# A change to a kernel

A Trainium2 kernel in raw Bass. Each change is traced through the code before it is run; then its result is given, and at the end why.

## The inputs

The reference program's inputs, by name, type and shape:

~~~text
x: float32 [384, 1024]
src: int32 [12672]
dst: int32 [12672]
edge_type_5: int32 [12672]
L0_gnn_edge_type_weights: float32 [4]
L0_gnn_wq: float32 [1024, 1024]
L0_gnn_bq: float32 [1024]
L0_gnn_wk: float32 [1024, 1024]
L0_gnn_bk: float32 [1024]
L0_gnn_wv: float32 [1024, 1024]
L0_gnn_bv: float32 [1024]
L0_gnn_wiq: float32 [1024, 1024]
L0_gnn_biq: float32 [1024]
L0_gnn_wik: float32 [1024, 1024]
L0_gnn_bik: float32 [1024]
L0_gnn_wiv: float32 [1024, 1024]
L0_gnn_biv: float32 [1024]
L0_gnn_wo: float32 [1024, 1024]
L0_gnn_bo: float32 [1024]
L0_ffn_W1: float32 [4096, 1024]
L0_ffn_b1: float32 [4096]
L0_ffn_W2: float32 [1024, 4096]
L0_ffn_b2: float32 [1024]
~~~

## The kernel

This version passes the check below. Parts that the changes do not touch are left out, as marked.

~~~python
from contextlib import ExitStack
import concourse.bass as bass
from concourse import mybir
F32 = mybir.dt.float32
F32R = mybir.dt.float32r
BF16 = mybir.dt.bfloat16
F16 = mybir.dt.float16
I32 = mybir.dt.int32
ALU = mybir.AluOpType
ACT = mybir.ActivationFunctionType
AX = mybir.AxisListType
P = 128
N = 384
NT = N // P
D = 1024
KO = D // P
HD = 64
PAIRS = D // (2 * HD)
F = 4 * D
FT = F // P
# ... lines 21 to 34 stand in the diff
BANK_PROJ, BANK_SCORE, BANK_TURN, BANK_PV = 0, 3, 5, 7
BANK_MASK = 3
BANK_HID, BANK_Y = 0, 2
# ... lines 38 to 41 left out
def wait(eng, sem, value):
    if not (isinstance(value, int) and value <= 0):
        eng.wait_ge(sem, value)
def gnn_ffn_kernel(nc, x, edge_rows, edge_cols, edge_w, w_slabs, biases, bo, ffn_slabs, b1, b2, out):
    ctx = ExitStack()
    early, edges, pairs = ExitStack(), ExitStack(), ExitStack()
    late = ExitStack()
    with ctx:
        def sb(name, shape, dt, scope=ctx):
            return scope.enter_context(nc.sbuf_tensor(name, shape, dt))
        def sem(name):
            return ctx.enter_context(nc.semaphore(name))
        xs = sb("xs", [P, NT, D], F32)
        raw = sb("raw", [P, 3, D], F32)
        w_hi = sb("w_hi", [P, 3, D], F32R)
        w_lo = sb("w_lo", [P, 3, D], F32R)
# ... lines 58 to 63 left out
        ident = sb("ident", [P, P], F32)
# ... lines 65 to 69 left out
        gsum = sb("gsum", [P, 2], F32)
        thr = sb("thr", [P, 2], F32)
        hs = sb("hs", [P, 8], F32)
# ... lines 73 to 101 stand in the diff
        k2_hi = sb("k2_hi", [P, N], F32R, pairs)
        k2_lo = sb("k2_lo", [P, N], F32R, pairs)
        v2T = sb("v2T", [P, N], F32, pairs)
# ... lines 105 to 116 left out
        h2_hi = sb("h2_hi", [P, KO, N], F16, late)
        h2_lo = sb("h2_lo", [P, KO, N], F16, late)
        act = sb("act", [P, 2, N], F32, late)
        act_hi = sb("act_hi", [P, 2, N], F16, late)
        act_lo = sb("act_lo", [P, 2, N], F16, late)
# ... lines 122 to 136 stand in the diff
        pre = sem("pre")
        a_pre = sem("a_pre")
        w_hi_made, w_lo_made, slab_done = sem("w_hi_made"), sem("w_lo_made"), sem("slab_done")
        wo_lo_made = [sem(f"wo_lo_made{k}") for k in range(3, KO)]
        proj_hi_made, proj_lo_made = sem("proj_hi_made"), sem("proj_lo_made")
        ln_turned, ln_hi, ln_lo = sem("ln_turned"), sem("ln_hi"), sem("ln_lo")
# ... lines 143 to 152 stand in the diff
        turned_done, turn_hi, turn_lo = sem("turned_done"), sem("turn_hi"), sem("turn_lo")
        pv_done, pv_hi, pv_lo = sem("pv_done"), sem("pv_hi"), sem("pv_lo")
        gsum_made, gsum_all = sem("gsum_made"), sem("gsum_all")
# ... lines 156 to 158 left out
        b1_max, b1_all = sem("b1_max"), sem("b1_all")
        ffn_in = [[sem(f"ffn_in{m}{u}") for u in range(2)] for m in range(2)]
        sgn_made, tern_made = sem("sgn_made"), sem("tern_made")
        hid_done, relu_done = sem("hid_done"), sem("relu_done")
        act_hi_made, act_lo_made = sem("act_hi_made"), sem("act_lo_made")
# ... lines 164 to 173 stand in the diff
        def _(sp):
            sp.dma_start(ew[:], edge_w.partition_broadcast(P)).then_inc(ew_in, 16)
            for n in range(NT):
                sp.dma_start(xs[:, n], x[n * P:(n + 1) * P]).then_inc(x_in[n], 16)
            sp.dma_start(rows_i[:], edge_rows).then_inc(rows_in, 16)
            sp.dma_start(cols_i[:], edge_cols).then_inc(edges_in, 16)
            sp.dma_start(bias[:], biases).then_inc(const_in, 16)
            sp.wait_ge(key_made, 1)
# ... lines 182 to 200 stand in the diff
            def fetch_gamma(g, u):
                if isinstance(g, int) and g < 2:
                    sp.wait_ge(ln_turned, KO)
                else:
                    sp.wait_ge(gamma_done, g - 1)
                sp.dma_start(stream[:, 2 * u:2 * u + 2],
                             ffn_slabs[bass.ds(g * 2, 2)].rearrange("t p c -> p t c")).then_inc(gamma_in[u], 16)
            def iteration(i):
                fetch_gamma(i * 2, 0)
                fetch_slab(i * 3 + 3, 0)
                fetch_slab(i * 3 + 4, 1)
# ... lines 212 to 221 stand in the diff
            sp.wait_ge(slab_done, stage3)
            sp.dma_start(bor[:], bo.partition_broadcast(P)).then_inc(bo_in, 16)
            fetch_slab(stage3 + 5, 2)
            for k in (6, 7):
                sp.wait_ge(wo_lo_made[k - 6], 1)
                sp.dma_start(raw[:, k % 3], w_slabs[stage3 + k]).then_inc(raw_in[k % 3], 16)
            sp.dma_start(b2r[:], b2.partition_broadcast(P)).then_inc(b2_in, 16)
            def fetch_ffn(t, u):
                for m in range(2):
                    if isinstance(t, int) and t < 2:
                        sp.wait_ge(gamma_done, FT)
                    else:
                        sp.wait_ge(tern_made, t * 2 + m - 3)
                    sp.dma_start(stream[:, 2 * m + u], ffn_slabs[t + m * FT]).then_inc(ffn_in[m][u], 16)
# ... lines 236 to 240 left out
            for k in Y_ORDER:
                n, c = Y_PARTS[k]
                sp.wait_ge(y_ready[k], 1)
                sp.dma_start(out[n * P:(n + 1) * P, c * 512:(c + 1) * 512],
                             xs[:, n, c * 512:(c + 1) * 512]).then_inc(out_done, 16)
            sp.wait_ge(out_done, 16 * len(Y_PARTS))
        @block.gpsimd
# ... lines 248 to 289 stand in the diff
                                ALU.subtract).then_inc(wo_lo_made[k - 3], 1)
            pool.wait_ge(bo_in, 16)
            pool.wait_ge(h_made, 2 * NT)
            for n in range(NT):
                g.tensor_tensor(xs[:, n], xs[:, n], bor[:], ALU.add).then_inc(bo_added, 1)
            pool.wait_ge(b2_in, 16)
            for n in range(NT):
                pool.wait_ge(h2_made[n], 2)
                g.tensor_tensor(xs[:, n], xs[:, n], b2r[:], ALU.add).then_inc(b2_added, 1)
            pool.wait_ge(b2_added, NT)
            for i, (n, c) in enumerate(Y_BY_POOL):
                at = slice(c * 512, (c + 1) * 512)
                pool.wait_ge(y_scaled, i + 1)
                g.tensor_tensor(xs[:, n, at], xs[:, n, at], raw[:, n, at],
                                ALU.add).then_inc(y_ready[Y_PARTS.index((n, c))], 1)
        @block.scalar
        def _(eng):
            a = nc.scalar
            count = [0]
            def step(ins):
                count[0] += 1
                ins.then_inc(a_pre, 1)
                eng.wait_ge(a_pre, count[0])
            eng.wait_ge(ew_in, 16)
            step(a.activation(ew_s[:, 0], ew[:], ACT.Abs))
            step(a.activation(ew_s[:, 1], ew_s[:, 0], ACT.Exp, scale=-1.0))
            step(a.activation(ew_s[:, 2], ew_s[:, 1], ACT.Ln, bias=1.0))
            step(a.activation(ew_s[:, 4], ew_s[:, 0], ACT.Sqrt))
            def root(k, tiles):
# ... lines 319 to 325 stand in the diff
                a.activation(w_hi[:, j], raw[:, j], ACT.Copy).then_inc(w_hi_made, 1)
            split_at(0, 0)
            split_at(0, 1)
            for ko in range(KO):
                eng.wait_ge(ln_turned, ko + 1)
                a.activation(hT_hi[:, ko], bank[ko][:, 0:N], ACT.Copy).then_inc(ln_hi, 1)
            split_at(0, 2)
            def magnitudes(g, u):
                eng.wait_ge(gamma_in[u], (g // 2 + 1) * 16 if isinstance(g, int) else g * 8 + 16 - 8 * u)
                flat = stream[:, 2 * u:2 * u + 2].rearrange("p a b -> p (a b)")
                a.activation(flat, flat, ACT.Abs,
                             accum_out=gacc[:, bass.ds(g, 1)]).then_inc(gamma_done, 1)
            eng.wait_ge(const_in, 32)
            def stage1(i):
                for j in range(3):
                    if not isinstance(i, int) or j:
                        split_at(i + (j + 2) // 3, (j + 2) % 3)
                    if j == 0 or j == 1 and not isinstance(i, int):
                        magnitudes(i * 2 + j, j)
                    eng.wait_ge(slab_done, i * 3 + j + 1)
                    a.activation(qkv_hi[j][:, bass.ds(i, 1), :], bank[BANK_PROJ + j][:, 0:N], ACT.Identity,
                                 bias=bias[:, j, bass.ds(i, 1)]).then_inc(proj_hi_made, 1)
# ... lines 348 to 351 left out
            def stage2(i, project, attend):
                p = i - 1
                s = (i + KO) * 3
                def split_out(k):
                    eng.wait_ge(raw_in[k % 3], (2 * PAIRS + k // 3) * 16 + 16)
                    eng.wait_ge(slab_done, stage3)
                    a.activation(wo_hi[:, k - 3], raw[:, k % 3], ACT.Copy).then_inc(w_hi_made, 1)
                def exp(k):
                    eng.wait_ge(max_neg, p * 6 + k + 1)
                    a.activation(probs[:, k], probs[:, k], ACT.Exp, bias=sm[:, 1, k:k + 1], scale=0.125,
                                 accum_out=sm[:, 2, k:k + 1]).then_inc(exped, 1)
                def turn(k):
                    n, h = k // 2, k % 2
                    eng.wait_ge(turned_done, p * 7 + k + 2)
# ... lines 366 to 434 left out
                if project:
                    split_at(i + KO + 1, 1)
                    magnitudes((i + KO) * 2, 0)
                if attend:
                    pv_out(1)
                if project:
# ... lines 441 to 447 stand in the diff
            def signs(t, u, m):
                eng.wait_ge(ffn_in[m][u], (t // 2 + 1) * 16 if isinstance(t, int) else t * 8 + 16 - 8 * u)
                wait(eng, tern_made, t * 2 + m - 3)
                a.activation(sgn[:, m, u], stream[:, 2 * m + u], ACT.Sign, bias=thr[:, m:m + 1]).then_inc(sgn_made, 1)
            def ln_high(n):
                for half in range(2):
                    eng.wait_ge(ln_turned, KO + 2 * n + half + 1)
                    a.activation(h2_hi[:, half * 4:half * 4 + 4, n * P:(n + 1) * P],
                                 bank[H_BANKS[n][half]][:].rearrange("p (a b) -> p a b", a=4), ACT.Copy,
                                 scale=H_SCALE).then_inc(ln_hi, 1)
            eng.wait_ge(gsum_all, 2)
# ... lines 459 to 467 left out
            def relu(t, u):
                eng.wait_ge(hid_done, t + 1)
                wait(eng, act_lo_made, t - 1)
                a.activation(act[:, u], bank[BANK_HID + u][:, 0:N], ACT.Relu, bias=b1s[:, bass.ds(t, 1)],
                             scale=hs[:, 4:5]).then_inc(relu_done, 1)
                eng.wait_ge(relu_done, t + 1)
                wait(eng, y_step, t - 1)
# ... lines 475 to 482 left out
            for k, (n, c) in enumerate(Y_PARTS):
                if (n, c) in Y_BY_POOL:
                    eng.wait_ge(y_done, k + 1)
                    a.activation(raw[:, n, c * 512:(c + 1) * 512], bank[BANK_Y + 2 * n + c][:], ACT.Copy,
                                 scale=hs[:, 5:6]).then_inc(y_scaled, 1)
        @block.vector
        def _(dve):
            v = nc.vector
            count = [0]
            def step(ins):
                count[0] += 1
# ... lines 494 to 514 stand in the diff
                step(v.reciprocal(ln_s[:, 2, tiles], ln_s[:, 1, tiles]))
                step(v.tensor_tensor(ln_s[:, 3, tiles], ln_s[:, 2, tiles], ln_s[:, 0, tiles], ALU.mult))
                step(v.scalar_tensor_tensor(out=ln_s[:, 4, tiles], in0=ln_s[:, 3, tiles], scalar=0.25,
                                            in1=ln_s[:, 1, tiles], op0=ALU.mult, op1=ALU.add))
                v.reciprocal(ln_s[:, 5, tiles], ln_s[:, 4, tiles]).then_inc(scale_made, 1)
                dve.wait_ge(scale_made, k + 1)
            def normalized(h, n, half, made):
                at = slice(half * D // 2, (half + 1) * D // 2)
                v.tensor_scalar(h[:, n, at], xs[:, n, at], mv[:, n, 0:1], ln_s[:, 5, n:n + 1], ALU.subtract,
                                ALU.mult).then_inc(made, 1)
            for n in range(NT):
# ... lines 526 to 528 left out
                for c in range(2):
                    step(v.bn_stats(stats[:, n, c], xs[:, n, c * 512:(c + 1) * 512]))
                ins = v.bn_aggr(mv[:, n], stats[:, n])
            step(ins)
            scales(0, slice(0, NT))
# ... lines 534 to 566 stand in the diff
                                ALU.subtract).then_inc(ln_lo, 1)
            def low_of(out_ap, i, j, b):
                dve.wait_ge(proj_hi_made, i * 3 + j + 1)
                return v.scalar_tensor_tensor(out=out_ap[0], in0=bank[BANK_PROJ + j][:, 0:N], scalar=b,
                                              in1=out_ap[1].bitcast(F32), op0=ALU.add, op1=ALU.subtract)
# ... lines 572 to 644 stand in the diff
                step(v.tensor_scalar(hsi[:, 0:1], hs[:, 2:3].bitcast(I32), 23, None, ALU.logical_shift_right))
                step(v.tensor_scalar(hsi[:, 1:2], hsi[:, 0:1], -1.0, 268.0, ALU.mult, ALU.add))
                step(v.tensor_scalar(hsi[:, 2:3], hsi[:, 0:1], 14.0, None, ALU.subtract))
                step(v.tensor_scalar(hs[:, 3:4].bitcast(I32), hsi[:, 1:2], 23, None, ALU.logical_shift_left))
# ... lines 649 to 683 stand in the diff
                    dve.wait_ge(exped, p * 6 + k + 1)
                    v.reciprocal(sm[:, 3, k:k + 1], sm[:, 2, k:k + 1]).then_inc(inv_made, 1)
                    dve.wait_ge(inv_made, p * 6 + k + 1)
                    v.tensor_scalar(probs[:, k], probs[:, k], sm[:, 3, k:k + 1], None, ALU.mult).then_inc(normed, 1)
                def turn_v():
                    dve.wait_ge(turn_hi, p * 7 + 1)
                    v.tensor_tensor(v2_lo[:].rearrange("p a b -> p (a b)"), bank[BANK_TURN][:, 0:N],
                                    v2_hi[:].rearrange("p a b -> p (a b)").bitcast(F32),
                                    ALU.subtract).then_inc(turn_lo, 1)
                def turn(k):
                    n, h = k // 2, k % 2
                    at = slice(n * P, (n + 1) * P)
                    dve.wait_ge(turn_hi, p * 7 + k + 2)
                    v.tensor_tensor(pT_lo[h][:, :, at],
                                    bank[BANK_TURN + (k + 1) % 2][:, 0:N].rearrange("p (a b) -> p a b", a=NT),
                                    pT_hi[h][:, :, at].bitcast(F32), ALU.subtract).then_inc(turn_lo, 1)
                def pv_out(h):
                    rows = slice(HD * h, HD * h + HD)
                    dve.wait_ge(pv_hi, p * 2 + h + 1)
                    v.tensor_tensor(hT_lo[rows, bass.ds(p, 1), :], bank[BANK_PV][rows, 0:N],
                                    hT_hi[rows, bass.ds(p, 1), :].bitcast(F32), ALU.subtract).then_inc(pv_lo, 1)
                def project_out(j):
                    low_of(((q2_lo, k2_lo)[j][:], (q2_hi, k2_hi)[j][:]), i + KO, j,
                           bias[:, 3 + j, bass.ds(i, 1)]).then_inc(proj_lo_made, 1)
# ... lines 708 to 712 left out
                def thresholds():
                    dve.wait_ge(gsum_all, 1)
                    step(v.tensor_scalar(gsum[:], bank[BANK_PV][:, 0:2], 1.0 / (F * D), None, ALU.mult))
                    v.tensor_scalar(thr[:], gsum[:], EPS, 0.5, ALU.add, ALU.mult).then_inc(gsum_all, 1)
                if not project:
# ... lines 718 to 737 left out
                    v.tensor_tensor(wo_lo[:, 2], raw[:, 2], wo_hi[:, 2].bitcast(F32),
                                    ALU.subtract).then_inc(wo_lo_made[2], 1)
# ... lines 740 to 774 left out
                if project:
                    split_at(i + KO + 1, 0)
                    split_at(i + KO + 1, 1)
# ... lines 778 to 784 stand in the diff
            hidden_scale()
            def ternary(t, u, m):
                dve.wait_ge(sgn_made, t * 2 + m + 1)
                if m == 0:
                    wait(dve, hid_done, t - 1)
                else:
                    wait(dve, y_step, t - 1)
                v.scalar_tensor_tensor(out=tern[:, m, u], in0=stream[:, 2 * m + u], scalar=thr[:, m:m + 1],
                                       in1=sgn[:, m, u], op0=ALU.is_gt, op1=ALU.min).then_inc(tern_made, 1)
            def residual(k):
                n, c = Y_PARTS[k]
                at = slice(c * 512, (c + 1) * 512)
                dve.wait_ge(bo_added, n + 1)
                dve.wait_ge(o_done, k + 1)
                v.tensor_tensor(xs[:, n, at], xs[:, n, at], bank[k][:], ALU.add).then_inc(x_added, 1)
# ... lines 800 to 803 left out
            def ln_low(n):
                for half in range(2):
                    at = (slice(None), slice(half * 4, half * 4 + 4), slice(n * P, (n + 1) * P))
                    dve.wait_ge(ln_hi, KO + 2 * n + half + 1)
                    v.scalar_tensor_tensor(out=h2_lo[at], in0=bank[H_BANKS[n][half]][:].rearrange(
                        "p (a b) -> p a b", a=4), scalar=H_SCALE, in1=h2_hi[at],
                        op0=ALU.mult, op1=ALU.subtract).then_inc(ln_lo, 1)
# ... lines 811 to 835 left out
            def act_low(t, u):
                dve.wait_ge(act_hi_made, t + 1)
                v.tensor_tensor(act_lo[:, u], act[:, u], act_hi[:, u], ALU.subtract).then_inc(act_lo_made, 1)
# ... lines 839 to 846 left out
            dve.wait_ge(b2_added, NT)
            for k, (n, c) in enumerate(Y_PARTS):
                if (n, c) not in Y_BY_POOL:
                    dve.wait_ge(y_done, k + 1)
                    at = slice(c * 512, (c + 1) * 512)
                    v.scalar_tensor_tensor(out=xs[:, n, at], in0=bank[BANK_Y + 2 * n + c][:], scalar=hs[:, 5:6],
                                           in1=xs[:, n, at], op0=ALU.mult, op1=ALU.add).then_inc(y_ready[k], 1)
# ... lines 854 to 860 stand in the diff
                    for ko in range(half * KO // 2, (half + 1) * KO // 2):
                        ins = t_.transpose(bank[ko][:, n * P:(n + 1) * P], stream[:, n, ko * P:(ko + 1) * P], ident[:])
                        if n == NT - 1:
                            ins.then_inc(ln_turned, 1)
            def passes(outp, l_hi, l_lo, r_hi, r_lo, first, last):
# ... lines 866 to 868 left out
            def project(s, j, r_hi, r_lo, kos):
                if kos[0] == 0:
                    pe.wait_ge(w_lo_made, s + 1)
                for ko in kos:
                    if isinstance(s, int) and s == 0:
                        pe.wait_ge(ln_lo, ko + 1)
                    w = slice(ko * P, (ko + 1) * P)
                    ins = passes(bank[BANK_PROJ + j][:, 0:N], w_hi[:, j, w], w_lo[:, j, w], r_hi[:, ko], r_lo[:, ko],
# ... lines 877 to 920 stand in the diff
                    if y == 0:
                        pe.wait_ge(pv_lo, 2 * PAIRS - 1)
                    elif y == 2:
                        pe.wait_ge(proj_hi_made, stage3)
                    elif y == 3:
                        pe.wait_ge(score_max, 6 * PAIRS)
                    elif y == 5:
                        pe.wait_ge(turn_lo, 7 * PAIRS)
                for ko in kos:
                    if ko < 3:
                        pe.wait_ge(w_lo_made, stage3 + ko + 1)
# ... lines 932 to 934 left out
                    nodes_at, at = slice(n * P, (n + 1) * P), slice(c * 512, (c + 1) * 512)
# ... lines 936 to 939 left out
            def stage2(i, do_project, attend):
# ... lines 941 to 957 left out
                def score(n):
# ... lines 959 to 964 left out
                    at = slice(n * P, (n + 1) * P)
# ... lines 966 to 972 left out
                def turn_v():
# ... lines 974 to 976 left out
                    for n in range(NT):
                        at = slice(n * P, (n + 1) * P)
# ... lines 979 to 1004 left out
                if attend and not do_project:
                    pe.wait_ge(gsum_made, 1)
                    pe.wait_ge(pv_lo, 2 * PAIRS - 1)
                    t_.matmul(bank[BANK_PV][:, 0:2], ones[:], gsum[:], start=True, stop=True).then_inc(gsum_all, 1)
# ... lines 1009 to 1021 left out
                pv(0)
                proj(2, 0)
                pv(1)
# ... lines 1025 to 1031 stand in the diff
            pe.wait_ge(pv_lo, 2 * PAIRS + 1)
            def turn_tile(n):
                for half in range(2):
# ... lines 1035 to 1042 left out
            def hidden(t, u, nodes_from=0, nodes_to=N, kos=range(KO)):
                pe.wait_ge(tern_made, t * 2 + 1)
                wait(pe, relu_done, t - 1)
                at = slice(nodes_from, nodes_to)
# ... lines 1047 to 1092 left out
def kernel(x, src, dst, edge_type_5, L0_gnn_edge_type_weights, L0_gnn_wq, L0_gnn_bq, L0_gnn_wk, L0_gnn_bk,
# ... lines 1094 to 1098 left out
    def slabs(w):
        w = np.asarray(w)
        o, i = w.shape
        return w.reshape(o // P, P, i // P, P).transpose(0, 3, 2, 1).reshape(o // P, P, i)
    def turns(*ws):
        s = np.stack([slabs(w) for w in ws], axis=1)
        return s.reshape(-1, P, D)
    def columns(a):
# ... lines 1107 to 1119 stand in the diff
    }
    arrays = {f"in_{k}": np.ascontiguousarray(v) for k, v in arrays.items()}
    nc = bacc.Bacc("TRN2", target_bir_lowering=False, num_devices=1)
    args = [nc.dram_tensor(k, v.shape, mybir.dt.from_np(v.dtype), kind="ExternalInput").ap() for k, v in arrays.items()]
# ... lines 1124 to 1127 left out
~~~

## The check

Each version is built for the chip and then run in the instruction-level simulator with its race detector on. The run must end, and the outputs must be finite and agree with the reference within bounds. A version can fail by a data race, a semaphore race, a deadlock, NaN or inf, wrong values, a read of memory that it has not written, or a refusal by the build. The simulator fills memory that was never written with NaN and refuses most reads of bytes that still belong to an earlier tile. The race detector takes semaphore waits and drains, with what follows from them, as order. Queue order serves between TensorE's matmuls and transposes, except in the row-tile case below; on another engine it does not order a compute instruction's write after an earlier compute instruction's read, whatever the distance. It also counts as data races, when nothing orders them, two engines on one PSUM bank and 32-partition quadrant, reads included; two matmuls from different row tiles of one tiling mode into one bank and quadrant; and two Pool instructions in which different Q7 cores both read or both write the same 16 partitions, the cores being counted from each operand's start partition. A wait on an engine's compute instruction covers its earlier compute instructions. Most reads of SBUF or PSUM bytes last written under another tensor's name are refused, padding included.

## Change 1, to the kernel above

~~~diff
--- before.py
+++ after.py
@@ -21,14 +21,14 @@
 E = 12672
 CH = E // P
 CPI = 16
-CPI0 = 3
-SPLIT = (range(0, 8), range(8, 12), range(12, 16))
+TABLES = 3
+CPT = CH // TABLES
+LOSER = float(1 << 18)
 COMPARED = (range(0, 5), range(5, 11), range(11, 16))
-GROUP_A = CPI0 + 3 * CPI
 ETYPES = 4
 EPS = 1e-5
-NEG = -3.0e38
-EXP_BASE = 20
+UNSET = 3.0e38
+SIGN = -(1 << 31)
 WO_BY_POOL = (3, 4, 6, 7)
 H_SCALE = 1024.0
 H_SUM_MAX = 1024.0
@@ -73,29 +73,27 @@
         hsi = sb("hsi", [P, 4], I32)
         qkv_hi = [sb(f"qkv_hi{j}", [P, KO, N], F32R, early) for j in range(3)]
         qkv_lo = [sb(f"qkv_lo{j}", [P, KO, N], F32R, early) for j in range(3)]
-        mask8 = sb("mask8", [P, NT, N], F32, early)
+        mask_n = sb("mask_n", [P, NT, N], F32, early)
         probs = sb("probs", [P, 6, N], F32, early)
         sm = sb("sm", [P, 4, 6], F32, early)
         ew = sb("ew", [P, ETYPES], F32, early)
         ew_s = sb("ew_s", [P, 5, ETYPES], F32, early)
-        src_hot = sb("src_hot", [P, 4, N], BF16, edges)
-        dst_hot = sb("dst_hot", [P, 4, N], BF16, edges)
-        nodes = sb("nodes", [P, N], F16, edges)
+        ew_n = sb("ew_n", [P, 3, ETYPES], F32, early)
         later = sb("later", [P, P], F32, edges)
-        ident_b = sb("ident_b", [P, P], BF16, edges)
-        diag_hot = sb("diag_hot", [P, NT, N], BF16, edges)
-        zeros_b = sb("zeros_b", [P, N], BF16, edges)
-        tile_row = sb("tile_row", [P, NT], F32, edges)
+        off_diag = sb("off_diag", [P, P], F32, edges)
+        on_diag = sb("on_diag", [P, P], F32, edges)
         rows_i = sb("rows_i", [CH, 2, P], I32, edges)
         key_rows = sb("key_rows", [CH, P], F32, edges)
         cols_i = sb("cols_i", [P, 3, CH], I32, edges)
-        cols_f = sb("cols_f", [P, 2, CH], F32, edges)
         key_col = sb("key_col", [P, CH], F32, edges)
-        expo = sb("expo", [P, NT, N], I32, edges)
-        ebase = sb("ebase", [P, CH], I32, edges)
-        etmp = sb("etmp", [P, 2, CH], I32, edges)
+        codes = sb("codes", [P, 2, CH], I32, edges)
+        picked = sb("picked", [P, CH], F32, edges)
         later_n = sb("later_n", [P, CPI], F32, edges)
-        value = sb("value", [P, CPI], F32, edges)
+        first_table = sb("first_table", [P, NT, N], F32, edges)
+        zeros = sb("zeros", [P, NT, N], F32, edges)
+        cell = sb("cell", [P, CH], I32, edges)
+        value = sb("value", [P, CH], F32, edges)
+        table_sb = [sb(f"table_sb{t}", [P, NT, N], F32, edges) for t in range(1, TABLES)]
         edges.close()
         q2_hi = sb("q2_hi", [P, N], F32R, pairs)
         q2_lo = sb("q2_lo", [P, N], F32R, pairs)
@@ -122,15 +120,13 @@
         late.close()
         bank = [ctx.enter_context(nc.psum_tensor(f"bank{i}", [P, 512], F32)) for i in range(8)]
         key_dram = nc.dram_tensor("key_scratch", [CH * P], F32, kind="Internal").ap()
-        bits = [probs[:, 2 * n].bitcast(I32) for n in range(NT)]
-        m_f = [probs[:, 2 * n + 1] for n in range(NT)]
-        first_keys = mask8[:, 0]
-        key_bc = probs[:, 0:6, :]
+        tables = [nc.dram_tensor(f"mask_table{t}", [N * N, 1], F32, kind="Internal").ap() for t in range(TABLES)]
+        key_bc = probs[:, 0:6, :].rearrange("p a b -> p (a b)")
         x_in = [sem(f"x_in{n}") for n in range(NT)]
         ew_in = sem("ew_in")
         edges_in, const_in, rows_in = sem("edges_in"), sem("const_in"), sem("rows_in")
         raw_in = [sem(f"raw_in{j}") for j in range(3)]
-        key_out, first_key_in, key_in = sem("key_out"), sem("first_key_in"), sem("key_in")
+        key_out, key_in = sem("key_out"), sem("key_in")
         gamma_in = [sem(f"gamma_in{u}") for u in range(2)]
         consts = sem("consts")
         key_made = sem("key_made")
@@ -143,10 +139,11 @@
         var_made, sd_made = sem("var_made"), sem("sd_made")
         h_made = sem("h_made")
         gamma_done = sem("gamma_done")
-        keys_used, valued = sem("keys_used"), sem("valued")
-        hot_made, hot_used = sem("hot_made"), sem("hot_used")
-        group_done, group_read = sem("group_done"), sem("group_read")
-        ew_exp = sem("ew_exp")
+        keys_used, cells_made, values_made = sem("keys_used"), sem("cells_made"), sem("values_made")
+        ew_made, first_made = sem("ew_made"), sem("first_made")
+        tables_set = sem("tables_set")
+        scattered = [sem(f"scattered{t}") for t in range(TABLES)]
+        table_in = [sem(f"table_in{t}") for t in range(TABLES)]
         mask_made = [sem(f"mask_made{n}") for n in range(NT)]
         scored, score_max, max_neg, exped, inv_made, normed = (
             sem("scored"), sem("score_max"), sem("max_neg"), sem("exped"), sem("inv_made"), sem("normed"))
@@ -164,10 +161,9 @@
         y_step, y_done, y_scaled, out_done = sem("y_step"), sem("y_done"), sem("y_scaled"), sem("out_done")
         y_ready = [sem(f"y_ready{k}") for k in range(len(Y_PARTS))]
         b2_in = sem("b2_in")
-        b2_added, diag_made = sem("b2_added"), sem("diag_made")
+        b2_added = sem("b2_added")
         scores_seen = sem("scores_seen")
-        bits_read, coded = sem("bits_read"), sem("coded")
-        p_pre, expo_read = sem("p_pre"), sem("expo_read")
+        p_pre = sem("p_pre")
         block = ctx.enter_context(nc.Block())
         stage3 = 2 * PAIRS * 3
         @block.sync
@@ -182,19 +178,19 @@
             sp.dma_start(key_dram.rearrange("(c p) -> c p", p=P), key_rows[:]).then_inc(key_out, 16)
             sp.dma_start(raw[:, 0], w_slabs[0]).then_inc(raw_in[0], 16)
             sp.wait_ge(key_out, 16)
-            sp.dma_start(first_keys[:, 0:CPI0 * P],
-                         key_dram[0:CPI0 * P].partition_broadcast(P)).then_inc(first_key_in, 16)
+            sp.dma_start(key_bc[:, 0:CPI * P],
+                         key_dram[0:CPI * P].partition_broadcast(P)).then_inc(key_in, 16)
             for j in range(1, 3):
                 sp.dma_start(raw[:, j], w_slabs[j]).then_inc(raw_in[j], 16)
-            flat_keys = key_bc.rearrange("p a b -> p (a b)")
-            sp.dma_start(flat_keys[:, 0:CPI * P],
-                         key_dram[CPI0 * P:(CPI0 + CPI) * P].partition_broadcast(P)).then_inc(key_in, 16)
+            sp.wait_ge(first_made, NT + 1)
+            sp.dma_start(tables[0].rearrange("(n p m) o -> p n (m o)", n=NT, p=P), first_table[:]).then_inc(tables_set, 16)
+            for t in range(1, TABLES):
+                sp.dma_start(tables[t].rearrange("(n p m) o -> p n (m o)", n=NT, p=P), zeros[:]).then_inc(tables_set, 16)
             sp.dma_start(b1c[:], b1).then_inc(const_in, 16)
-            def fetch_keys(b):
+            def fetch_keys(b, chunks):
                 sp.wait_ge(keys_used, b)
-                sp.dma_start(flat_keys[:, 0:CPI * P],
-                             key_dram[bass.ds(b * (CPI * P) + (CPI0 - CPI) * P, CPI * P)].partition_broadcast(P)
-                             ).then_inc(key_in, 16)
+                sp.dma_start(key_bc[:, 0:chunks * P],
+                             key_dram[bass.ds(b * (CPI * P), chunks * P)].partition_broadcast(P)).then_inc(key_in, 16)
             def fetch_slab(s, j):
                 wait(sp, w_lo_made, s - 2)
                 sp.dma_start(raw[:, j], w_slabs[s]).then_inc(raw_in[j], 16)
@@ -212,10 +208,11 @@
                 fetch_gamma(i * 2 + 1, 1)
                 fetch_slab(i * 3 + 5, 2)
             iteration(0)
-            with sp.Fori(1, KO - 2) as i:
-                fetch_keys(i + 1)
+            with sp.Fori(1, CH // CPI) as i:
+                fetch_keys(i, CPI)
                 iteration(i)
-            with sp.Fori(KO - 2, KO + PAIRS) as i:
+            fetch_keys(CH // CPI, CH % CPI)
+            with sp.Fori(CH // CPI, KO + PAIRS) as i:
                 iteration(i)
             fetch_slab(stage3 + 3, 0)
             fetch_slab(stage3 + 4, 1)
@@ -248,42 +245,49 @@
         def _(pool):
             g = nc.gpsimd
             g.memset(ones[:], 1.0).then_inc(consts, 1)
-            g.memset(zeros_b[:], 0.0).then_inc(consts, 1)
-            pool.wait_ge(consts, 2)
+            pool.wait_ge(consts, 1)
             g.affine_select(out=ident[:], in_=ones[:], compare_op=ALU.is_equal, fill=0.0, base=0,
                             pattern=[[1, P]], channel_multiplier=-1).then_inc(consts, 1)
             g.affine_select(out=later[:], in_=ones[:], compare_op=ALU.is_gt, fill=0.0, base=0,
                             pattern=[[1, P]], channel_multiplier=-1).then_inc(consts, 1)
-            g.iota(nodes[:], [[1, N]], base=0, channel_multiplier=0,
-                   allow_small_or_imprecise_dtypes=True).then_inc(consts, 1)
-            g.iota(tile_row[:], [[P, NT]], base=0, channel_multiplier=1,
-                   allow_small_or_imprecise_dtypes=True).then_inc(consts, 1)
-            g.iota(ebase[:, 0:GROUP_A], [[ETYPES, GROUP_A]], base=EXP_BASE, channel_multiplier=0).then_inc(consts, 1)
-            g.iota(ebase[:, GROUP_A:CH], [[ETYPES, CH - GROUP_A]], base=EXP_BASE,
-                   channel_multiplier=0).then_inc(consts, 1)
-            pool.wait_ge(consts, 8)
-            g.tensor_copy(ident_b[:], ident[:]).then_inc(consts, 1)
-            for j in range(3):
-                pool.wait_ge(w_hi_made, j + 1)
-                g.tensor_tensor(w_lo[:, j], raw[:, j], w_hi[:, j].bitcast(F32), ALU.subtract).then_inc(w_lo_made, 1)
-            pool.wait_ge(b1_max, 1)
-            g.partition_all_reduce(hs[:, 1:2], hs[:, 0:1], P, bass.bass_isa.ReduceOp.max).then_inc(b1_all, 1)
             pcount = [0]
             def step(ins):
                 pcount[0] += 1
                 ins.then_inc(p_pre, 1)
                 pool.wait_ge(p_pre, pcount[0])
-            pool.wait_ge(coded, NT)
-            n = NT - 1
-            g.tensor_scalar(mask8[:, n], expo[:, n], 0.0, NEG, ALU.is_equal, ALU.mult).then_inc(expo_read, 1)
-            pool.wait_ge(expo_read, 1)
-            for t in range(ETYPES):
-                step(g.tensor_scalar(m_f[n], bits[n], float(t), ew_s[:, 3, t:t + 1], ALU.is_equal, ALU.mult))
-                ins = g.tensor_tensor(mask8[:, n], mask8[:, n], m_f[n], ALU.add)
-                if t < ETYPES - 1:
-                    step(ins)
-                else:
-                    ins.then_inc(mask_made[n], 1)
+            g.memset(zeros[:], 0.0).then_inc(first_made, 1)
+            step(g.memset(first_table[:], UNSET))
+            pool.wait_ge(consts, 3)
+            step(g.tensor_scalar(off_diag[:], ident[:], 0.0, UNSET, ALU.is_equal, ALU.mult))
+            pool.wait_ge(ew_in, 16)
+            pool.wait_ge(a_pre, 3)
+            step(g.tensor_scalar(ew_n[:, 0], ew[:], 0.0, None, ALU.max))
+            step(g.tensor_tensor(ew_n[:, 1], ew_n[:, 0], ew_s[:, 2], ALU.add))
+            g.tensor_scalar(ew_n[:, 2], ew_n[:, 1], -8.0, None, ALU.mult).then_inc(ew_made, 1)
+            pool.wait_ge(ew_made, 1)
+            step(g.tensor_scalar(on_diag[:], ident[:], ew_n[:, 2, ETYPES - 1:ETYPES], None, ALU.mult))
+            for n in range(NT):
+                g.tensor_tensor(first_table[:, n, n * P:(n + 1) * P], on_diag[:], off_diag[:],
+                                ALU.add).then_inc(first_made, 1)
+            for j in range(3):
+                pool.wait_ge(w_hi_made, j + 1)
+                g.tensor_tensor(w_lo[:, j], raw[:, j], w_hi[:, j].bitcast(F32), ALU.subtract).then_inc(w_lo_made, 1)
+            pool.wait_ge(tables_set, 16 * TABLES)
+            pool.wait_ge(values_made, 1)
+            for c in range(CH):
+                t, s = c % TABLES, c // TABLES
+                if c % CPI == 0:
+                    pool.wait_ge(cells_made, c // CPI + 1)
+                if s:
+                    pool.wait_ge(scattered[t], 16 * s)
+                g.indirect_dma_start(out=tables[t], out_offset=bass.IndirectOffsetOnAxis(ap=cell[:, c:c + 1], axis=0),
+                                     in_=value[:, c:c + 1], in_offset=None, bounds_check=N * N - 1,
+                                     oob_is_err=False).then_inc(scattered[t], 16)
+            for t, dest in enumerate((mask_n, *table_sb)):
+                pool.wait_ge(scattered[t], 16 * CPT)
+                g.dma_start(dest[:], tables[t].rearrange("(n p m) o -> p n (m o)", n=NT, p=P)).then_inc(table_in[t], 16)
+            pool.wait_ge(b1_max, 1)
+            g.partition_all_reduce(hs[:, 1:2], hs[:, 0:1], P, bass.bass_isa.ReduceOp.max).then_inc(b1_all, 1)
             for k in WO_BY_POOL:
                 pool.wait_ge(w_hi_made, stage3 + k + 1)
                 g.tensor_tensor(wo_lo[:, k - 3], raw[:, k % 3], wo_hi[:, k - 3].bitcast(F32),
@@ -319,7 +323,7 @@
                 eng.wait_ge(var_made, k + 1)
                 a.activation(ln_s[:, 1, tiles], ln_s[:, 0, tiles], ACT.Sqrt, scale=0.25).then_inc(sd_made, 1)
             root(0, slice(0, NT))
-            a.activation(ew_s[:, 4], ew_s[:, 0], ACT.Exp, scale=-1.0).then_inc(ew_exp, 1)
+            a.activation(ew_s[:, 3], ew_s[:, 0], ACT.Exp, scale=-1.0)
             def split_at(i, j):
                 eng.wait_ge(raw_in[j], i * 16 + 16)
                 wait(eng, slab_done, i * 3 + j - 2)
@@ -441,7 +445,6 @@
                     magnitudes((i + KO) * 2 + 1, 1)
                     project_out(2)
             stage2(0, True, False)
-            eng.wait_ge(expo_read, 1)
             with eng.Fori(1, PAIRS) as i:
                 stage2(i, True, True)
             stage2(PAIRS, False, True)
@@ -494,21 +497,24 @@
                 ins.then_inc(pre, 1)
                 dve.wait_ge(pre, count[0])
             dve.sem_inc(pv_lo, 1)
-            evalue = etmp[:, 1].bitcast(F32)
             def row_keys():
                 dve.wait_ge(rows_in, 16)
                 v.scalar_tensor_tensor(out=key_rows[:], in0=rows_i[:, 0], scalar=float(N), in1=rows_i[:, 1],
                                        op0=ALU.mult, op1=ALU.add).then_inc(key_made, 1)
-            def edge_values():
-                dve.wait_ge(consts, 9)
+            def edge_keys():
                 dve.wait_ge(edges_in, 16)
-                v.tensor_copy(cols_f[:], cols_i[:, 0:2])
                 step(v.scalar_tensor_tensor(out=key_col[:], in0=cols_i[:, 0], scalar=float(N), in1=cols_i[:, 1],
                                             op0=ALU.mult, op1=ALU.add))
-                step(v.tensor_scalar(etmp[:, 0], cols_i[:, 2], float(ETYPES - 1), None, ALU.add))
-                step(v.tensor_scalar(etmp[:, 1], etmp[:, 0], ETYPES - 1, None, ALU.bitwise_and))
-                step(v.tensor_tensor(etmp[:, 0], etmp[:, 1], ebase[:], ALU.add))
-                step(v.tensor_scalar(etmp[:, 1], etmp[:, 0], 23, None, ALU.logical_shift_left))
+            def edge_values():
+                dve.wait_ge(ew_made, 1)
+                step(v.tensor_scalar(codes[:, 0], cols_i[:, 2], float(ETYPES - 1), None, ALU.add))
+                step(v.tensor_scalar(codes[:, 1], codes[:, 0], ETYPES - 1, None, ALU.bitwise_and))
+                step(v.tensor_scalar(value[:], codes[:, 1], 0.0, ew_n[:, 2, 0:1], ALU.is_equal, ALU.mult))
+                for t in range(1, ETYPES):
+                    step(v.tensor_scalar(picked[:], codes[:, 1], float(t), ew_n[:, 2, t:t + 1], ALU.is_equal, ALU.mult))
+                    step(v.tensor_tensor(value[:], value[:], picked[:], ALU.add))
+                v.tensor_scalar(value[:].bitcast(I32), value[:].bitcast(I32), SIGN, None,
+                                ALU.bitwise_or).then_inc(values_made, 1)
             def scales(k, tiles):
                 v.tensor_scalar(ln_s[:, 0, tiles], mv[:, tiles, 1], EPS, None, ALU.add).then_inc(var_made, 1)
                 dve.wait_ge(sd_made, k + 1)
@@ -534,33 +540,24 @@
             for half in range(2):
                 for n in range(NT):
                     normalized(stream, n, half, h_made)
-            edge_values()
+            edge_keys()
             def split_at(i, j):
                 dve.wait_ge(w_hi_made, i * 3 + j + 1)
                 v.tensor_tensor(w_lo[:, j], raw[:, j], w_hi[:, j].bitcast(F32), ALU.subtract).then_inc(w_lo_made, 1)
-            def compare(cols, chunks, n, fetch):
-                flat = key_bc.rearrange("p a b -> p (a b)") if n == CPI else first_keys
-                if n == CPI0:
-                    dve.wait_ge(first_key_in, 16)
-                elif chunks[0] == 0:
-                    dve.wait_ge(key_in, fetch * 16)
+            def compare(block, chunks, n):
+                if chunks[0] == 0:
+                    dve.wait_ge(key_in, block * 16 + 16)
+                    wait(dve, cells_made, block)
                 for c in chunks:
-                    ins = v.scalar_tensor_tensor(out=flat[:, c * P:(c + 1) * P], in0=flat[:, c * P:(c + 1) * P],
-                                                 scalar=key_col[:, bass.ds(cols + c, 1)], in1=later[:],
+                    ins = v.scalar_tensor_tensor(out=key_bc[:, c * P:(c + 1) * P], in0=key_bc[:, c * P:(c + 1) * P],
+                                                 scalar=key_col[:, bass.ds(block * CPI + c, 1)], in1=later[:],
                                                  op0=ALU.is_equal, op1=ALU.mult, accum_out=later_n[:, c:c + 1])
                 if chunks[-1] == n - 1:
                     ins.then_inc(keys_used, 1)
-                    dve.wait_ge(keys_used, fetch + 1)
-                    v.scalar_tensor_tensor(out=value[:, 0:n], in0=later_n[:, 0:n], scalar=0.0,
-                                           in1=evalue[:, bass.ds(cols, n)], op0=ALU.is_equal,
-                                           op1=ALU.mult).then_inc(valued, 1)
-                    dve.wait_ge(valued, fetch + 1)
-            def hot(col, c):
-                slot = col % 4 if isinstance(col, int) else (CPI0 + c) % 4
-                wait(dve, hot_used, col - 3)
-                v.tensor_scalar(src_hot[:, slot], nodes[:], cols_f[:, 0, bass.ds(col, 1)], None, ALU.is_equal)
-                v.tensor_scalar(dst_hot[:, slot], nodes[:], cols_f[:, 1, bass.ds(col, 1)], value[:, c:c + 1],
-                                ALU.is_equal, ALU.mult).then_inc(hot_made, 1)
+                    dve.wait_ge(keys_used, block + 1)
+                    at = bass.ds(block * CPI, n)
+                    v.scalar_tensor_tensor(out=cell[:, at], in0=later_n[:, 0:n], scalar=LOSER, in1=key_col[:, at],
+                                           op0=ALU.mult, op1=ALU.add).then_inc(cells_made, 1)
             for ko in range(KO):
                 dve.wait_ge(ln_hi, ko + 1)
                 v.tensor_tensor(hT_lo[:, ko], bank[ko][:, 0:N], hT_hi[:, ko].bitcast(F32),
@@ -572,73 +569,32 @@
             def low_q(i, j):
                 at = bass.ds(i, 1)
                 low_of((qkv_lo[j][:, at, :], qkv_hi[j][:, at, :]), i, j, bias[:, j, at]).then_inc(proj_lo_made, 1)
-            def diagonal():
-                for n in range(NT):
-                    ins = v.tensor_scalar(diag_hot[:, n], nodes[:], tile_row[:, n:n + 1],
-                                          2.0 ** (EXP_BASE - 1 - 127), ALU.is_equal, ALU.mult)
-                ins.then_inc(diag_made, 1)
             def low_before(i, j):
                 low_q(i - (1 if j == 0 else 0), (j + 2) % 3)
             def first_iteration():
-                compare(0, range(CPI0), CPI0, 0)
-                for c in range(CPI0):
-                    hot(c, c)
-                compare(CPI0, range(CPI // 2), CPI, 1)
+                compare(0, range(CPI), CPI)
+                edge_values()
                 low_q(0, 0)
                 dve.wait_ge(w_lo_made, 3)
                 split_at(1, 0)
                 low_q(0, 1)
                 split_at(1, 1)
-                compare(CPI0, range(CPI // 2, CPI), CPI, 1)
-            def stage1(i, next_edges=True, group_ends=False):
-                after = i * CPI + CPI0
+            def stage1(i, chunks):
                 for j in range(3):
-                    for c in SPLIT[j]:
-                        hot(i * CPI + (CPI0 - CPI + c), c)
                     low_before(i, j)
                     split_at(i + (j + 2) // 3, (j + 2) % 3)
-                    if group_ends and j == 1:
-                        diagonal()
-                    if group_ends and j == 2:
-                        read_group_a()
-                    if next_edges:
-                        compare(after, COMPARED[j], CPI, i + 1)
-            def read_group_a():
-                dve.wait_ge(group_done, 1)
-                for n in range(NT):
-                    ins = v.tensor_scalar(expo[:, n], bank[BANK_MASK + n][:, 0:N].bitcast(I32), 23, None,
-                                          ALU.logical_shift_right)
-                ins.then_inc(group_read, 1)
+                    if chunks == CPI:
+                        compare(i, COMPARED[j], CPI)
+                    elif chunks and j == 0:
+                        compare(i, range(chunks), chunks)
             first_iteration()
             dve.wait_ge(const_in, 32)
             v.tensor_reduce(hs[:, 0:1], b1c[:], AX.X, ALU.max, apply_absolute_value=True).then_inc(b1_max, 1)
-            with dve.Fori(1, 3) as i:
-                stage1(i)
-            stage1(3, group_ends=True)
-            dve.wait_ge(ew_exp, 1)
-            step(v.tensor_scalar(ew_s[:, 3], ew[:], 0.0, None, ALU.max))
-            step(v.tensor_tensor(ew_s[:, 4], ew_s[:, 3], ew_s[:, 2], ALU.add))
-            step(v.tensor_scalar(ew_s[:, 3], ew_s[:, 4], 8.0, None, ALU.mult))
-            with dve.Fori(4, KO - 2) as i:
-                stage1(i)
-            stage1(KO - 2, False)
-            def last_edges():
-                dve.wait_ge(group_done, 2)
-                dve.wait_ge(group_read, 1)
-                for n in range(NT):
-                    ins = v.tensor_scalar(bits[n], bank[BANK_MASK + n][:, 0:N].bitcast(I32), 23, None,
-                                          ALU.logical_shift_right)
-                ins.then_inc(bits_read, 1)
-                dve.wait_ge(bits_read, 1)
-                for n in range(NT):
-                    ins = v.scalar_tensor_tensor(out=m_f[n].bitcast(I32), in0=bits[n], scalar=0.0,
-                                                 in1=expo[:, n], op0=ALU.is_equal, op1=ALU.mult)
-                step(ins)
-                for n in range(NT):
-                    ins = v.tensor_tensor(expo[:, n], bits[n], m_f[n].bitcast(I32), ALU.add)
-                step(ins)
-                for n in range(NT):
-                    v.tensor_scalar(bits[n], expo[:, n], ETYPES - 1, None, ALU.bitwise_and).then_inc(coded, 1)
+            with dve.Fori(1, CH // CPI) as i:
+                stage1(i, CPI)
+            stage1(CH // CPI, CH % CPI)
+            stage1(KO - 1, 0)
+            low_q(KO - 1, 2)
             def hidden_scale():
                 dve.wait_ge(b1_all, 1)
                 step(v.tensor_scalar(hs[:, 2:3], hs[:, 1:2], H_SUM_MAX, None, ALU.add))
@@ -649,35 +605,23 @@
                 step(v.tensor_scalar(hs[:, 5:6].bitcast(I32), hsi[:, 2:3], 23, None, ALU.logical_shift_left))
                 step(v.tensor_scalar(hs[:, 4:5], hs[:, 3:4], 1.0 / H_SCALE, None, ALU.mult))
                 step(v.tensor_scalar(b1s[:], b1c[:], hs[:, 3:4], None, ALU.mult))
-            def make_mask(n, weights=range(ETYPES)):
-                dve.wait_ge(coded, NT)
-                if weights[0] == 0:
-                    step(v.tensor_scalar(mask8[:, n], expo[:, n], 0.0, NEG, ALU.is_equal, ALU.mult))
-                for t in weights:
-                    step(v.tensor_scalar(m_f[n], bits[n], float(t), ew_s[:, 3, t:t + 1], ALU.is_equal,
-                                         ALU.mult))
-                    ins = v.tensor_tensor(mask8[:, n], mask8[:, n], m_f[n], ALU.add)
-                    if t < ETYPES - 1:
+            def make_mask(n):
+                for t in range(1, TABLES):
+                    dve.wait_ge(table_in[t - 1], 16)
+                    dve.wait_ge(table_in[t], 16)
+                    ins = v.copy_predicated(mask_n[:, n], table_sb[t - 1][:, n].bitcast(I32), table_sb[t - 1][:, n])
+                    if t < TABLES - 1:
                         step(ins)
                     else:
                         ins.then_inc(mask_made[n], 1)
-            for j in range(3):
-                low_before(KO - 1, j)
-                split_at(KO - 1 + (j + 2) // 3, (j + 2) % 3)
-                if j == 0:
-                    last_edges()
-                else:
-                    make_mask(0, range(ETYPES)[2 * j - 2:2 * j])
-            low_q(KO - 1, 2)
-            make_mask(1, range(2))
             def stage2(i, project, attend):
                 p = i - 1
                 def mask_scores(k):
                     dve.wait_ge(scored, p * 6 + k + 1)
                     dve.sem_inc(scores_seen, 1)
                     dve.wait_ge(mask_made[k // 2], 1)
-                    v.tensor_tensor_reduce(probs[:, k], bank[BANK_SCORE + k % 2][:, 0:N], mask8[:, k // 2],
-                                           1.0, -3.4e38, ALU.add, ALU.max, sm[:, 0, k:k + 1]).then_inc(score_max, 1)
+                    v.tensor_tensor_reduce(probs[:, k], bank[BANK_SCORE + k % 2][:, 0:N], mask_n[:, k // 2],
+                                           1.0, -3.4e38, ALU.subtract, ALU.max, sm[:, 0, k:k + 1]).then_inc(score_max, 1)
                     dve.wait_ge(score_max, p * 6 + k + 1)
                     v.tensor_scalar(sm[:, 1, k:k + 1], sm[:, 0, k:k + 1], -0.125, None, ALU.mult).then_inc(max_neg, 1)
                 def norm(k):
@@ -778,7 +722,8 @@
                 if attend:
                     pv_out(1)
             stage2(0, True, False)
-            make_mask(1, range(2, ETYPES))
+            for n in range(NT):
+                make_mask(n)
             with dve.Fori(1, PAIRS) as i:
                 stage2(i, True, True)
             stage2(PAIRS, False, True)
@@ -854,7 +799,7 @@
         @block.tensor
         def _(pe):
             t_ = nc.tensor
-            pe.wait_ge(consts, 9)
+            pe.wait_ge(consts, 3)
             for half in range(2):
                 for n in range(NT):
                     pe.wait_ge(h_made, NT * half + n + 1)
@@ -877,44 +822,14 @@
                                  ko == 0, ko == KO - 1)
                 if kos[-1] == KO - 1:
                     ins.then_inc(slab_done, 1)
-            def scatter(col, c, first=False):
-                slot = col % 4 if isinstance(col, int) else (CPI0 + c) % 4
-                pe.wait_ge(hot_made, col + 1)
-                for n in range(NT):
-                    ins = t_.matmul(bank[BANK_MASK + n][:, 0:N], src_hot[:, slot, n * P:(n + 1) * P],
-                                    dst_hot[:, slot], start=first, stop=False)
-                ins.then_inc(hot_used, 1)
-            def flat_add(table, first, last):
-                for n in range(NT):
-                    ins = t_.matmul(bank[BANK_MASK + n][:, 0:N], ident_b[:], table(n), start=first, stop=last)
-                return ins
             def project1(i, j):
                 wait(pe, proj_lo_made, i * 3 + j - 2)
                 project(i * 3 + j, j, hT_hi, hT_lo, range(KO))
-            def stage1(i, begun=False):
-                for j in range(3):
-                    if j or not begun:
-                        project1(i, j)
-                    for c in SPLIT[j]:
-                        scatter(i * CPI + (CPI0 - CPI + c), c)
             for j in range(3):
                 project1(0, j)
-                if j == 1:
-                    for c in range(CPI0):
-                        scatter(c, c, c == 0)
-            with pe.Fori(1, 4) as i:
-                stage1(i)
-            pe.wait_ge(diag_made, 1)
-            flat_add(lambda n: diag_hot[:, n], False, True).then_inc(group_done, 1)
-            project1(4, 0)
-            pe.wait_ge(group_read, 1)
-            flat_add(lambda n: zeros_b[:], True, False)
-            stage1(4, begun=True)
-            with pe.Fori(5, KO - 1) as i:
-                stage1(i)
-            flat_add(lambda n: zeros_b[:], False, True).then_inc(group_done, 1)
-            for j in range(3):
-                project1(KO - 1, j)
+            with pe.Fori(1, KO) as i:
+                for j in range(3):
+                    project1(i, j)
             def out_part(y, kos):
                 n, c = Y_PARTS[y]
                 if kos[0] == 0:
@@ -1025,7 +940,6 @@
                 proj(2, 1)
                 proj(2, 2)
             stage2(0, True, False)
-            pe.wait_ge(bits_read, 1)
             with pe.Fori(1, PAIRS) as i:
                 stage2(i, True, True)
             stage2(PAIRS, False, True)
@@ -1107,13 +1021,15 @@
         return np.ascontiguousarray(np.asarray(a).reshape(-1, P).T)
     w_slabs = np.concatenate([turns(L0_gnn_wq, L0_gnn_wk, L0_gnn_wv),
                               turns(L0_gnn_wiq, L0_gnn_wik, L0_gnn_wiv), np.asarray(L0_gnn_wo).T.reshape(KO, P, D)])
+    def chunks(a):
+        return np.asarray(a).reshape(TABLES, CPT, P).transpose(1, 0, 2).reshape(CH, P)
     biases = np.stack([columns(b) for b in (L0_gnn_bq, L0_gnn_bk, L0_gnn_bv, L0_gnn_biq, L0_gnn_bik, L0_gnn_biv)],
                       axis=1)
     ffn_slabs = np.concatenate([slabs(L0_ffn_W1), np.asarray(L0_ffn_W2).T.reshape(FT, P, D)])
     arrays = {
         "x": np.asarray(x),
-        "edge_rows": np.stack([np.asarray(a).reshape(CH, P) for a in (src, dst)], axis=1),
-        "edge_cols": np.stack([columns(a) for a in (src, dst, edge_type_5)], axis=1),
+        "edge_rows": np.stack([chunks(a) for a in (src, dst)], axis=1),
+        "edge_cols": np.stack([chunks(a).T for a in (src, dst, edge_type_5)], axis=1),
         "edge_w": np.asarray(L0_gnn_edge_type_weights),
         "w_slabs": w_slabs, "biases": biases, "bo": np.asarray(L0_gnn_bo), "ffn_slabs": ffn_slabs,
         "b1": columns(L0_ffn_b1), "b2": np.asarray(L0_ffn_b2),
~~~

### Trace

1. Hunks, in order.
   - Constants: TABLES = 3, CPT = 33, LOSER = 2^18, UNSET = 3e38, SIGN.
   - SBUF: hot and exponent buffers go. mask_n and ew_n are added in `early`; off_diag, on_diag, codes, picked, first_table, zeros, cell, value and table_sb are added in `edges`.
   - DRAM: three mask tables. Semaphores: cells_made, values_made, ew_made, first_made, tables_set, scattered[3], table_in[3].
   - SP: key fetches per block, table initialisation DMAs.
   - Pool: builds ew_n and first_table, issues 99 scatters and three loads.
   - ACT: the wait on expo_read goes. DVE: cells and values replace the hot rows; make_mask uses copy_predicated; mask_scores subtracts.
   - PE: the scatter matmuls and the bits_read wait go; consts is 3.
   - Host: chunks are permuted.

2. Edge order. `reshape(TABLES, CPT, P).transpose(1, 0, 2)` puts source chunk 33t+s in row 3s+t. Scatter c uses t = c % 3, s = c // 3, so c=0 is table 0 chunk 0, c=50 is t=2, s=16, and c=98 is t=2, s=32. Each table takes one third of the edges in order, and copy_predicated lets tables 1 and 2 override table 0. Later edges win, as before.

3. Do duplicates inside one scatter collide? `later` holds j > p, so later_n counts later equal keys. The cell is key + 262144·later_n; the largest key is 147455, so any loser lies beyond `bounds_check=N * N - 1`. Winners are unique, as the Trainium skill's "DMA: Bandwidth & Descriptors" demands.

4. Values. The code (type+3)&3 selects ew_n[:, 2, t] = -8·softplus, and the subtraction gives +8·softplus. The diagonal uses type 3, which equals the old exponent 19 & 3. Unset cells give score − 3e38. Here every written value is a nonzero predicate, while zeros stay false. The table layout (n p m) with m = 384 matches [src, dst].

5. Key blocks. Block 0 waits key_in 16, block 3 waits 64, block 6 (three chunks) waits 112. SP issues block i after keys_used ≥ i. For i=5, block 4 finished in stage1(4). For block 6, keys_used 6 comes at the end of stage1(5), whose slabs 18 and 19 are fetched in iteration(5). No cycle appears. cells_made reaches 7 = 98 // 16 + 1. The DVE loop runs 1..5, then stage1(6, 3), stage1(7, 0), low_q(7, 2), the same low and split sequence as before.

6. Does DVE read `later` before it is written, now that the consts wait has gone? Compare comes after `dve.wait_ge(ln_hi, ko + 1)`; ACT's ln_hi follows ln_turned, and PE begins with `pe.wait_ge(consts, 3)`. Closed.

7. Pool start. first_made reaches 1+3 = 4 = NT+1. The memset, off_diag and on_diag are stepped, a_pre ≥ 3 covers Ln, and all operands are SBUF. ew_made needs only early ACT work, so edge_values is not blocked. Scatters wait for tables_set 48 and for values_made. Each table's next scatter waits 16·s, and the loads wait 16·33 = 528. DRAM tables are ordered.

8. PSUM. Banks 3 and 4 lose their mask users, so bits_read has nothing left to guard there. ln reads of those banks precede the end of the first projection through ln_lo.

9. Space and overlap. `edges` closes and `pairs` reuses its start. The edges offsets are later 0, off_diag 512, on_diag 1024, rows_i 1536, key_rows 2560, cols_i 3072, key_col 4260, codes 4656, picked 5448, later_n 5844, first_table 5908 to 10516, zeros to 15124, cell, value, then table_sb 15916 to 25132. Pairs gives q2_hi, q2_lo, k2_hi, k2_lo four times 1536 = 6144, then v2T 6144 to 7680. Small padding changes nothing. The printed q2, k2 and v2T plus two v2 and four pT tensors of 4608 come to about 29 KB, above 25 KB, so the peak should not grow much beyond ew_n's 48 bytes.

10. table_sb, cell and value: are they overwritten while in use? Bytes above 15124 belong to the later pairs tensors. pT is written after probabilities are normed by DVE, which comes after all three make_mask calls and their table_in waits. Those loads follow all scatters. Closed, given that placement.

11. first_table: who orders its last reader before v2T? The reader is SP's DMA `tables[0]... first_table[:]` with `.then_inc(tables_set, 16)`. The only wait is Pool's `pool.wait_ge(tables_set, 16 * TABLES)`. The writer of v2T is ACT, in the projection of stage2(0), waiting on slab_done and bias. The slab_done chain goes PE, w_lo_made, proj_lo_made, DVE and ACT. Pool's contribution to w_lo_made is its first three slabs, issued before the tables_set wait. After that wait Pool increments scattered, table_in, b1_all and wo_lo_made only. DVE first waits table_in in make_mask, after `stage2(0, True, False)`. So no semaphore path leads from tables_set to the v2T write.

12. Could ACT's raw_in waits close it, being for later DMAs on SP's queue? The same Trainium skill page says completion is not FIFO per issuing engine, and two DMAs on one queue are not ordered. SP itself never waits on tables_set. k2_lo, ending at 6144 and written by DVE, may also touch first_table's first bytes at 5908. In time the DMA ends tens of microseconds before, but elapsed time is not order. Left-out lines are unchanged, so they cannot name tables_set.

13. Forecast. Arithmetic, counts, scatters and merge appear sound, and no deadlock shows. The open item is the SP read of first_table against the v2T write over the same SBUF bytes, ordered only if the detector credits DMA queue order. That makes a data race the leading failure, with a pass as the alternative.

Verdict before the run: it fails with a data race (chance of passing: 44 in 100).

### Result

The version passed the check. It also gave the right result on a Trainium2 chip.

## Why change 1 passed

A near version failed with a data race:

~~~text
RaceCondition: Single-core race (core 0)
WRITE(later_n) without proper synchronization with prior op READ(later_n) which is DVE instruction #85, but this WRITE is only synchronized with DVE instructions through #84.
Prior Instruction I-1554 : DVE TensorScalarPtr out=[dt.int32@cell_set:R[DVE_tmp_1552][[99, 128], [1, 16]]] in=[dt.float32@later_n_set:[[16, 128], [1, 16]], 262144, dt.float32@key_col_set:R[DVE_tmp_1402][[99, 128], [1, 16]]] op0=AluOpType.mult reverse0=False op1=AluOpType.add reverse1=False apply_transpose=False is_tensor_scalar_addr=False is_scalar_tensor_tensor=True is_tensor_tensor_scan=False negate_second_output=False  update:S[cells_made]++1
[cut]
~~~

From that version to this one:

~~~diff
--- before.py
+++ after.py
@@ -548,4 +548,5 @@
                 if chunks[0] == 0:
                     dve.wait_ge(key_in, block * 16 + 16)
+                    wait(dve, cells_made, block)
                 for c in chunks:
                     ins = v.scalar_tensor_tensor(out=key_bc[:, c * P:(c + 1) * P], in0=key_bc[:, c * P:(c + 1) * P],
~~~

The place that the near version breaks is the reuse of `later_n` across key blocks. Each comparison writes `accum_out=later_n[:, c:c + 1]`. The block then ends with a read of `later_n[:, 0:n]` that makes `cell` and increments `cells_made`. The existing `dve.wait_ge(keys_used, block + 1)` precedes that read, so it cannot cover it.

The line `wait(dve, cells_made, block)` does: block 1 waits for 1, block 5 for 5, block 6 for 6, and block 0 needs none. Without it, the near version's message names the int32 `cell` instruction, #85, as the reader, while the new write is synchronised only through #84. The check's rule decides the case: DVE queue order does not order a write after an earlier read.

The trace's feared overlap, `first_table` with `v2T`, likely closes another way. SP reads `first_table` before it issues `fetch_slab(i * 3 + 3, 0)`, and ACT waits on `raw_in` for those later slabs. The Trainium skill's "DMA: Bandwidth & Descriptors" says that on one queue of one SDMA engine a later completion guarantees that an earlier descriptor has finished reading. Both transfers have 128 partitions outermost, so both use all 16 engines. No message shows how the detector credits this. The near version on a chip: not run.

The trace in hindsight. Step 12 went wrong. It turned "two DMAs on one queue are not ordered" into a rule for every hazard. The page's gap concerns an earlier DMA's writes; it guarantees earlier reads on the same engine and queue. SP's access to `first_table[:]` is a read, so ACT's `eng.wait_ge(raw_in[j], i * 16 + 16)` on later 128-partition slabs covers it. DVE follows through `w_hi_made`, which covers the possible `k2_lo` overlap too. Step 11 asked only about paths from `tables_set` and passed over these later completions.

Step 5 traced the key blocks through `key_in`, `keys_used` and `cells_made` as counts. It never asked what orders the next `accum_out=later_n[:, c:c + 1]` after the `cell` read, and never quoted `wait(dve, cells_made, block)`, the added line that answers this. The byte offsets in step 9 recount correctly. Step 8 names too few banks: the mask matmuls used `bank[BANK_MASK + n]` for three values of n, so banks 3, 4 and 5 lose them. Step 11's list of Pool's later increments is short too: it leaves out `bo_added`, `b2_added` and `y_ready`, which come too late to order the first `v2T` write.

To carry over. When a block loop reuses a small accumulator, look for a wait on its last reader before the next write. When a buffer's last user is a DMA read, check whether a wait on a later DMA of the same queue and the same engines covers it.
